# Filler matmuls that keep the tensor engine busy through the node projection of phase one and the first layer's fast path

A Trainium2 kernel in raw Bass, reviewed for correctness before it was run.

## The reference

~~~python
import numpy as np
import jax
import jax.numpy as jnp
def _softmax(x, axis=-1):
    return jax.nn.softmax(x, axis=axis)
def _gelu(x):
    return jax.nn.gelu(x, approximate=True)
def _silu(x):
    return jax.nn.silu(x)
def _sigmoid(x):
    return jax.nn.sigmoid(x)
def _layernorm(x, axis=-1, eps=1e-05):
    m = jnp.mean(x, axis=axis, keepdims=True)
    v = jnp.var(x, axis=axis, keepdims=True)
    return (x - m) / jnp.sqrt(v + eps)
def _scatter_add(tgt, idx, src, axis=0):
    return tgt.at[idx].add(src)
def _segment_sum(src, seg, n):
    return jax.ops.segment_sum(src, seg, n)
kernel_name = 'mk_gnn_resnorm_d2_gnn_r32_fb142f'
def setup_inputs(seed: int=0):
    np.random.seed(seed)
    _w = jnp.asarray
    def _rec_inputs():
        import jax
        import jax.numpy as jnp
        _gk = jax.random.key(seed)
        x = -0.0009044 + 1 * jax.random.normal(jax.random.fold_in(_gk, 1), (3125, 160), jnp.float32)
        src = jax.random.randint(jax.random.fold_in(_gk, 2), (100000,), 0, 3125, jnp.int32)
        dst = jax.random.randint(jax.random.fold_in(_gk, 3), (100000,), 0, 3125, jnp.int32)
        _o = jnp.argsort(dst, stable=True)
        src = src[_o]
        dst = dst[_o]
        edge_attr_3 = 0.00047201 + 1.00023 * jax.random.normal(jax.random.fold_in(_gk, 12), (100000, 3), jnp.float32)
        edge_attr_4 = -0.000149047 + 1.00006 * jax.random.normal(jax.random.fold_in(_gk, 13), (100000, 4), jnp.float32)
        edge_attr_64 = 0.000279952 + 1.00013 * jax.random.normal(jax.random.fold_in(_gk, 14), (100000, 64), jnp.float32)
        edge_attr_8 = 0.000735704 + 1.0001 * jax.random.normal(jax.random.fold_in(_gk, 15), (100000, 8), jnp.float32)
        node_vec1 = jax.random.uniform(jax.random.fold_in(_gk, 17), (3125, 1), jnp.float32, 0.0, 1)
        return (x, src, dst, edge_attr_3, edge_attr_4, edge_attr_64, edge_attr_8, node_vec1)
    x, src, dst, edge_attr_3, edge_attr_4, edge_attr_64, edge_attr_8, node_vec1 = _rec_inputs()
    def _L0_gnn_setup():
        import jax, jax.numpy as jnp
        import numpy as np
        N_NODES = 10000
        N_EDGES = 10000
        NUM_NEIGHBORS = 32.0
        INV_SQRT3 = 1.0 / np.sqrt(3.0)
        def _fctp_scalar_attr(xs, xv, Ws, Wv, a):
            out_s = xs @ Ws * (a / np.sqrt(xs.shape[1]))[:, None]
            out_v = jnp.einsum('nuc,uw->nwc', xv, Wv) * (a / np.sqrt(xv.shape[1]))[:, None, None]
            return (out_s, out_v)
        key = jax.random.key(seed)
        ks = jax.random.split(key, 16)
        f32 = jnp.float32
        return {'node_input': jax.random.normal(ks[0], (N_NODES, 160), f32), 'node_attr': jnp.ones((N_NODES, 1), f32), 'edge_attr': jax.random.normal(ks[1], (N_EDGES, 4), f32), 'edge_scalar_attr': jax.random.normal(ks[2], (N_EDGES, 8), f32), 'Wsc0': jax.random.normal(ks[3], (64, 64), f32), 'Wsc1': jax.random.normal(ks[4], (32, 32), f32), 'Wl1_0': jax.random.normal(ks[5], (64, 64), f32), 'Wl1_1': jax.random.normal(ks[6], (32, 32), f32), 'Wfc1': jax.random.normal(ks[7], (8, 64), f32), 'Wfc2': jax.random.normal(ks[8], (64, 64), f32), 'Wfc3': jax.random.normal(ks[9], (64, 192), f32), 'Wl2_s': jax.random.normal(ks[10], (96, 64), f32), 'Wl2_v': jax.random.normal(ks[11], (96, 32), f32), 'Wa': jax.random.normal(ks[12], (96, 1), f32), 'edge_src': jax.random.randint(ks[13], (N_EDGES,), 0, N_NODES), 'edge_dst': jax.random.randint(ks[14], (N_EDGES,), 0, N_NODES)}
    _L0_gnn_all = _L0_gnn_setup()
    _L0_gnn_in = {k: v for k, v in _L0_gnn_all.items() if k in ('Wsc0', 'Wsc1', 'Wl1_0', 'Wl1_1', 'Wfc1', 'Wfc2', 'Wfc3', 'Wl2_s', 'Wl2_v', 'Wa')}
    del _L0_gnn_all
    def _L1_gnn_setup():
        import jax, jax.numpy as jnp
        import numpy as np
        N_NODES = 10000
        N_EDGES = 10000
        MUL0, MUL1 = (64, 32)
        EDGE_DIM = 64
        W_NUMEL = 224
        DENOM = 32.0
        SQRT3 = 3.0 ** 0.5
        INV_SQRT3 = 1.0 / SQRT3
        INV_SQRT2 = 2.0 ** (-0.5)
        def _forward(node_feature, edge_attr, edge_feature, W_skip0, W_skip1, W_nl0, W_nl1, W_fc1, W_fc2, W_out_s, W_out_v, edge_index):
            N = node_feature.shape[0]
            E = edge_attr.shape[0]
            s = node_feature[:, :MUL0]
            v = node_feature[:, MUL0:].reshape(N, MUL1, 3)
            skip_s = s @ W_skip0
            skip_v = jnp.einsum('nmi,mk->nki', v, W_skip1)
            s = s @ W_nl0
            v = jnp.einsum('nmi,mk->nki', v, W_nl1)
            rhat = edge_attr / jnp.linalg.norm(edge_attr, axis=-1, keepdims=True)
            sh1 = SQRT3 * rhat
            w = jax.nn.relu(edge_feature @ W_fc1) @ W_fc2
            w0, w1, w2, w3, w4 = jnp.split(w, [64, 128, 160, 192], axis=-1)
            src, dst = (edge_index[0], edge_index[1])
            xs = s[dst]
            xv = v[dst]
            out0a = w0 * xs
            out0b = w3 * (jnp.einsum('emi,ei->em', xv, sh1) * INV_SQRT3)
            out1a = (w1 * xs)[:, :, None] * sh1[:, None, :]
            out1b = w2[:, :, None] * xv
            out1c = w4[:, :, None] * (jnp.cross(xv, sh1[:, None, :]) * INV_SQRT2)
            tp = jnp.concatenate([out0a, out0b, out1a.reshape(E, -1), out1b.reshape(E, -1), out1c.reshape(E, -1)], axis=-1)
            agg = jax.ops.segment_sum(tp, src, num_segments=N) / DENOM
            agg_s = agg[:, :96]
            agg_v = agg[:, 96:].reshape(N, 128, 3)
            out_s = agg_s @ W_out_s + skip_s
            out_v = jnp.einsum('nmi,mk->nki', agg_v, W_out_v) + skip_v
            fs = jax.nn.silu(out_s[:, :MUL0])
            gate = jax.nn.sigmoid(out_s[:, MUL0:MUL0 + 32])
            gv = gate[:, :, None] * out_v
            return jnp.concatenate([fs, gv.reshape(N, -1)], axis=-1)
        key = jax.random.key(seed)
        ks = jax.random.split(key, 12)
        def lin(k, fi, fo):
            return jax.random.normal(k, (fi, fo), jnp.float32) / np.float32(np.sqrt(fi))
        return {'node_feature': jax.random.normal(ks[0], (N_NODES, MUL0 + 3 * MUL1), jnp.float32), 'edge_attr': jax.random.normal(ks[1], (N_EDGES, 3), jnp.float32), 'edge_feature': jax.random.normal(ks[2], (N_EDGES, EDGE_DIM), jnp.float32), 'W_skip0': lin(ks[3], MUL0, 96), 'W_skip1': lin(ks[4], MUL1, 32), 'W_nl0': lin(ks[5], MUL0, MUL0), 'W_nl1': lin(ks[6], MUL1, MUL1), 'W_fc1': lin(ks[7], EDGE_DIM, 64), 'W_fc2': lin(ks[8], 64, W_NUMEL), 'W_out_s': lin(ks[9], 96, 96), 'W_out_v': lin(ks[10], 128, 32), 'edge_index': jax.random.randint(ks[11], (2, N_EDGES), 0, N_NODES)}
    _L1_gnn_all = _L1_gnn_setup()
    _L1_gnn_in = {k: v for k, v in _L1_gnn_all.items() if k in ('W_skip0', 'W_skip1', 'W_nl0', 'W_nl1', 'W_fc1', 'W_fc2', 'W_out_s', 'W_out_v')}
    del _L1_gnn_all
    return {'x': x, 'src': src, 'dst': dst, 'edge_attr_3': edge_attr_3, 'edge_attr_4': edge_attr_4, 'edge_attr_64': edge_attr_64, 'edge_attr_8': edge_attr_8, 'node_vec1': node_vec1, 'L0_gnn_Wsc0': _L0_gnn_in['Wsc0'], 'L0_gnn_Wsc1': _L0_gnn_in['Wsc1'], 'L0_gnn_Wl1_0': _L0_gnn_in['Wl1_0'], 'L0_gnn_Wl1_1': _L0_gnn_in['Wl1_1'], 'L0_gnn_Wfc1': _L0_gnn_in['Wfc1'], 'L0_gnn_Wfc2': _L0_gnn_in['Wfc2'], 'L0_gnn_Wfc3': _L0_gnn_in['Wfc3'], 'L0_gnn_Wl2_s': _L0_gnn_in['Wl2_s'], 'L0_gnn_Wl2_v': _L0_gnn_in['Wl2_v'], 'L0_gnn_Wa': _L0_gnn_in['Wa'], 'L1_gnn_W_skip0': _L1_gnn_in['W_skip0'], 'L1_gnn_W_skip1': _L1_gnn_in['W_skip1'], 'L1_gnn_W_nl0': _L1_gnn_in['W_nl0'], 'L1_gnn_W_nl1': _L1_gnn_in['W_nl1'], 'L1_gnn_W_fc1': _L1_gnn_in['W_fc1'], 'L1_gnn_W_fc2': _L1_gnn_in['W_fc2'], 'L1_gnn_W_out_s': _L1_gnn_in['W_out_s'], 'L1_gnn_W_out_v': _L1_gnn_in['W_out_v']}
def reference(x, src, dst, edge_attr_3, edge_attr_4, edge_attr_64, edge_attr_8, node_vec1, L0_gnn_Wsc0, L0_gnn_Wsc1, L0_gnn_Wl1_0, L0_gnn_Wl1_1, L0_gnn_Wfc1, L0_gnn_Wfc2, L0_gnn_Wfc3, L0_gnn_Wl2_s, L0_gnn_Wl2_v, L0_gnn_Wa, L1_gnn_W_skip0, L1_gnn_W_skip1, L1_gnn_W_nl0, L1_gnn_W_nl1, L1_gnn_W_fc1, L1_gnn_W_fc2, L1_gnn_W_out_s, L1_gnn_W_out_v):
    import jax
    import jax.numpy as jnp
    def _L0_gnn_ref(node_input, node_attr, edge_attr, edge_scalar_attr, Wsc0, Wsc1, Wl1_0, Wl1_1, Wfc1, Wfc2, Wfc3, Wl2_s, Wl2_v, Wa, edge_src, edge_dst):
        import jax, jax.numpy as jnp
        import numpy as np
        N_NODES = 10000
        N_EDGES = 10000
        NUM_NEIGHBORS = 32.0
        INV_SQRT3 = 1.0 / np.sqrt(3.0)
        def _fctp_scalar_attr(xs, xv, Ws, Wv, a):
            out_s = xs @ Ws * (a / np.sqrt(xs.shape[1]))[:, None]
            out_v = jnp.einsum('nuc,uw->nwc', xv, Wv) * (a / np.sqrt(xv.shape[1]))[:, None, None]
            return (out_s, out_v)
        N = node_input.shape[0]
        a = node_attr[:, 0]
        xs = node_input[:, :64]
        xv = node_input[:, 64:].reshape(N, 32, 3)
        sc_s, sc_v = _fctp_scalar_attr(xs, xv, Wsc0, Wsc1, a)
        f_s, f_v = _fctp_scalar_attr(xs, xv, Wl1_0, Wl1_1, a)
        h = jax.nn.gelu(edge_scalar_attr @ Wfc1 / np.sqrt(8.0))
        h = jax.nn.gelu(h @ Wfc2 / np.sqrt(64.0))
        w = h @ Wfc3 / np.sqrt(64.0)
        w0, w1, w2, w3 = (w[:, :64], w[:, 64:128], w[:, 128:160], w[:, 160:192])
        gs = f_s[edge_src]
        gv = f_v[edge_src]
        y0 = edge_attr[:, 0]
        y1 = edge_attr[:, 1:4]
        mid0 = w0 * gs * y0[:, None]
        mid1 = w3 * jnp.einsum('euc,ec->eu', gv, y1) * INV_SQRT3
        mid2 = (w1 * gs)[:, :, None] * y1[:, None, :]
        mid3 = w2[:, :, None] * gv * y0[:, None, None]
        inv = 1.0 / np.sqrt(NUM_NEIGHBORS)
        seg = lambda x: jax.ops.segment_sum(x, edge_dst, num_segments=N) * inv
        ns0, ns1, nv2, nv3 = (seg(mid0), seg(mid1), seg(mid2), seg(mid3))
        mid_s = jnp.concatenate([ns0, ns1], axis=1)
        mid_v = jnp.concatenate([nv2, nv3], axis=1)
        out_s = mid_s @ Wl2_s * (a / np.sqrt(96.0))[:, None]
        out_v = jnp.einsum('nuc,uw->nwc', mid_v, Wl2_v) * (a / np.sqrt(96.0))[:, None, None]
        alpha = mid_s @ Wa * (a / np.sqrt(96.0))[:, None]
        res_s = sc_s + alpha * out_s
        res_v = sc_v + alpha[:, :, None] * out_v
        return jnp.concatenate([res_s, res_v.reshape(N, 96)], axis=1)
    def _L1_gnn_ref(node_feature, edge_attr, edge_feature, W_skip0, W_skip1, W_nl0, W_nl1, W_fc1, W_fc2, W_out_s, W_out_v, edge_index):
        import jax, jax.numpy as jnp
        import numpy as np
        N_NODES = 10000
        N_EDGES = 10000
        MUL0, MUL1 = (64, 32)
        EDGE_DIM = 64
        W_NUMEL = 224
        DENOM = 32.0
        SQRT3 = 3.0 ** 0.5
        INV_SQRT3 = 1.0 / SQRT3
        INV_SQRT2 = 2.0 ** (-0.5)
        def _forward(node_feature, edge_attr, edge_feature, W_skip0, W_skip1, W_nl0, W_nl1, W_fc1, W_fc2, W_out_s, W_out_v, edge_index):
            N = node_feature.shape[0]
            E = edge_attr.shape[0]
            s = node_feature[:, :MUL0]
            v = node_feature[:, MUL0:].reshape(N, MUL1, 3)
            skip_s = s @ W_skip0
            skip_v = jnp.einsum('nmi,mk->nki', v, W_skip1)
            s = s @ W_nl0
            v = jnp.einsum('nmi,mk->nki', v, W_nl1)
            rhat = edge_attr / jnp.linalg.norm(edge_attr, axis=-1, keepdims=True)
            sh1 = SQRT3 * rhat
            w = jax.nn.relu(edge_feature @ W_fc1) @ W_fc2
            w0, w1, w2, w3, w4 = jnp.split(w, [64, 128, 160, 192], axis=-1)
            src, dst = (edge_index[0], edge_index[1])
            xs = s[dst]
            xv = v[dst]
            out0a = w0 * xs
            out0b = w3 * (jnp.einsum('emi,ei->em', xv, sh1) * INV_SQRT3)
            out1a = (w1 * xs)[:, :, None] * sh1[:, None, :]
            out1b = w2[:, :, None] * xv
            out1c = w4[:, :, None] * (jnp.cross(xv, sh1[:, None, :]) * INV_SQRT2)
            tp = jnp.concatenate([out0a, out0b, out1a.reshape(E, -1), out1b.reshape(E, -1), out1c.reshape(E, -1)], axis=-1)
            agg = jax.ops.segment_sum(tp, src, num_segments=N) / DENOM
            agg_s = agg[:, :96]
            agg_v = agg[:, 96:].reshape(N, 128, 3)
            out_s = agg_s @ W_out_s + skip_s
            out_v = jnp.einsum('nmi,mk->nki', agg_v, W_out_v) + skip_v
            fs = jax.nn.silu(out_s[:, :MUL0])
            gate = jax.nn.sigmoid(out_s[:, MUL0:MUL0 + 32])
            gv = gate[:, :, None] * out_v
            return jnp.concatenate([fs, gv.reshape(N, -1)], axis=-1)
        return _forward(node_feature, edge_attr, edge_feature, W_skip0, W_skip1, W_nl0, W_nl1, W_fc1, W_fc2, W_out_s, W_out_v, edge_index)
    edge_index = jnp.stack([src, dst])
    x = _layernorm(x + _L0_gnn_ref(x, node_vec1, edge_attr_4, edge_attr_8, L0_gnn_Wsc0, L0_gnn_Wsc1, L0_gnn_Wl1_0, L0_gnn_Wl1_1, L0_gnn_Wfc1, L0_gnn_Wfc2, L0_gnn_Wfc3, L0_gnn_Wl2_s, L0_gnn_Wl2_v, L0_gnn_Wa, src, dst), axis=-1)
    x = _layernorm(x + _L1_gnn_ref(x, edge_attr_3, edge_attr_64, L1_gnn_W_skip0, L1_gnn_W_skip1, L1_gnn_W_nl0, L1_gnn_W_nl1, L1_gnn_W_fc1, L1_gnn_W_fc2, L1_gnn_W_out_s, L1_gnn_W_out_v, edge_index), axis=-1)
    return x
_drawn_inputs = setup_inputs
def setup_inputs(seed=0):
    import zlib
    import numpy as np
    out = dict(_drawn_inputs(seed))
    spreads = {}
    factors = {'edge_attr_4': 2.896,
     'edge_attr_8': 3.07,
     'L0_gnn_Wl1_0': 3.248,
     'L0_gnn_Wl1_1': 3.579,
     'L0_gnn_Wfc1': 3.228,
     'L0_gnn_Wfc2': 3.04,
     'L0_gnn_Wfc3': 3.045,
     'L0_gnn_Wl2_s': 4.572,
     'L0_gnn_Wl2_v': 3.779,
     'L0_gnn_Wa': 2.672}
    for name, (base, spread) in spreads.items():
        noise = np.random.default_rng([zlib.crc32(name.encode()), seed]).standard_normal(out[name].shape)
        drawn = base * np.exp(spread * noise) if base else spread * noise
        out[name] = jnp.asarray(drawn.astype(out[name].dtype))
    for name, factor in factors.items():
        out[name] = (out[name] * factor).astype(out[name].dtype)
    return out
~~~

## The kernel before

This version passed the check below.

Parts that the change does not touch are left out, as marked.

~~~python
from contextlib import ExitStack
import concourse.bass as bass
from concourse import mybir
from concourse.alu_op_type import AluOpType as ALU
F32 = mybir.dt.float32
I32 = mybir.dt.int32
ACT = mybir.ActivationFunctionType
AX = mybir.AxisListType
N, E = 3125, 100000
FT = 5
P = 128
NT = -(-N // P)
NP = NT * P
NC = NT // FT
assert NT % FT == 0
S, V = 64, 32
D = S + 3 * V
G = 4
NGRP = -(-E // (P * G))
NGRP += NGRP % 2
TILES = NGRP * G
EP = TILES * P
GE = G * P
WIN = 24
SWEEP = -(-(N + 1) // WIN)
ACCW = max(NP, N + WIN, SWEEP * WIN)
NTAB = 4
ZROWS = -(-(N + P) // (NGRP // 2))
TROWS = NGRP // 2 * ZROWS
OW = 96 + 96
GW = S + 5 * V
W8 = 8
FW = 288
LW = OW + 1
ROWS = 7
CHUNK = (0, 32, 160)
BURST = 16
HOLD = 4
WF2_PARTS = ((0, 0, 160, 32), (0, 32, 0, 64), (1, 0, 64, 96), (1, 96, 192, 32),
             (2, 0, 128, 32), (2, 32, 192, 32), (2, 64, 128, 32), (2, 96, 192, 32))
RP = 112
RT = TILES // RP
assert RP * RT == TILES
NPAIR = TILES // 2
PER = 8
STEP = P // PER
SLACK = 3
TIN = (NGRP - 20) // PER + 1
TSTAGE = (NGRP - 29) // PER + 1
LAST = NT - 2
ROOT_OPS = 16
assert 2 <= TIN <= LAST and TSTAGE <= LAST
RING5 = 4
EPS = 1e-5
def since(eng, sem, count):
    if not isinstance(count, int) or count > 0:
        eng.wait_ge(sem, count)
def settled(eng, sem, count, passed):
    since(eng, sem, count)
    if not isinstance(count, int):
        eng.sem_inc(passed, 1)
def steps(eng, total, body, first, unroll):
    first = min(-(-first // unroll) * unroll, total)
    last = max(first, total // unroll * unroll)
    for s in range(first):
        body(s, s // unroll, s % unroll)
    if last > first:
        with eng.Fori(first // unroll, last // unroll) as j:
            for r in range(unroll):
                body(j * unroll + r, j, r)
    for s in range(last, total):
        body(s, s // unroll, s % unroll)
def idle_matmuls(pe, bank, square, count, times=4):
    for _ in range(count):
        pe.matmul(bank, square, square.unsqueeze(1).to_broadcast([P, times, P]), start=True, stop=True)
def lagged(s, j, r, lag, unroll):
    return s - lag, j + (r - lag) // unroll, (r - lag) % unroll
def runs(u, total):
    return not isinstance(u, int) or 0 <= u < total
def gnn_kernel(nc, t, out):
    top = ExitStack()
    with top:
        def sb(ctx, name, shape, dt=F32):
            return ctx.enter_context(nc.sbuf_tensor(name, shape, dt))
        def pb(ctx, name, shape, dt=F32):
            return ctx.enter_context(nc.psum_tensor(name, shape, dt))
        def sem(ctx, name):
            return ctx.enter_context(nc.semaphore(name))
        src_f = sb(top, "src_f", [P, TILES])
        rel_f = sb(top, "rel_f", [P, TILES])
        dst_f = sb(top, "dst_f", [P, TILES])
        src_i = sb(top, "src_i", [P, TILES], I32)
        pad_off = sb(top, "pad_off", [P, TILES])
        base_i = sb(top, "base_i", [P, NGRP], I32)
        tile_i = sb(top, "tile_i", [P, TILES], I32)
        slot_f = sb(top, "slot_f", [P, NGRP])
        rank_i = sb(top, "rank_i", [P, 2], I32)
        sh = sb(top, "sh", [P, TILES, 3])
        ident = sb(top, "ident", [P, P])
        f1 = sb(top, "f1", [P, NT, D])
        xres = sb(top, "xres", [P, NT, D])
        a_col = sb(top, "a_col", [P, NT])
        a2_col = sb(top, "a2_col", [P, NT])
        win_ok = sb(top, "win_ok", [P, 1], I32)
# ... lines 105 to 157 left out
        with ExitStack() as c1:
# ... lines 159 to 180 left out
            ps_n = [pb(c1, f"ps_n{i}", [P, 512]) for i in range(7)]
            ps_e = pb(c1, "ps_e", [P, 512])
            idx_in, tile_in, lane_ok = sem(c1, "idx_in"), sem(c1, "tile_in"), sem(c1, "lane_ok")
            dirs_in, dirs_ready, dirs_out, ones_out = (sem(c1, n) for n in ("dirs_in", "dirs_ready", "dirs_out", "ones_out"))
# ... lines 185 to 215 left out
                for a in range(RT):
                    sp.dma_start(dirs[:, a, :, :], ea3_rows[:, a, :, :]).then_inc(dirs_in, 16)
                sp.wait_ge(consts, 2)
                for a in range(RT):
                    sp.dma_start(sh_rows[:, a, 0, :], ones[0:RP, :]).then_inc(ones_out, 16)
                sp.wait_ge(w_zero, 2)
                for h in range(2):
                    sp.dma_start(w1[8 * h:8 * h + 8, S * h:S * h + S], t["L0_gnn_Wfc1"]).then_inc(w_in, 16)
                    sp.dma_start(w2[S * h:S * h + S, S * h:S * h + S], t["L0_gnn_Wfc2"]).then_inc(w_in, 16)
                    sp.dma_start(w3raw[S * h:S * h + S, :], t["L0_gnn_Wfc3"]).then_inc(w_in, 16)
                sp.dma_start(y[:, :, :], t["ea4"]).then_inc(y_in, 16)
                sp.wait_ge(dirs_ready, 1)
                for a in range(RT):
                    sp.dma_start(sh_rows[:, a, 1:4, :], dirs[:, a, :, :]).then_inc(dirs_out, 16)
                sp.wait_ge(dirs_out, 16 * RT)
                sp.wait_ge(ones_out, 16 * RT)
            @block.gpsimd
            def _(pool):
                pool.memset(w_v[:, :, :], 0.0).then_inc(wn_zero, 1)
                pool.memset(ident[:, :], 0.0).then_inc(consts, 1)
                pool.memset(ones[:, :], 1.0).then_inc(consts, 1)
                pool.wait_ge(consts, 2)
                pool.affine_select(out=ident[:, :], in_=ident[:, :], compare_op=ALU.not_equal, fill=1.0,
                                   base=0, pattern=[[-1, P]], channel_multiplier=1).then_inc(consts, 1)
                pool.iota(lane_i[:, :], pattern=[[0, 1]], base=0, channel_multiplier=1).then_inc(lane_ok, 1)
                for k in range(2):
                    pool.iota(rank_i[:, k:k + 1], pattern=[[0, 1]], base=(191 + k) << 23,
                              channel_multiplier=-(1 << 23)).then_inc(lane_ok, 1)
                pool.iota(even[:, :], pattern=[[STEP, NGRP]], base=-STEP * SLACK, channel_multiplier=0,
                          allow_small_or_imprecise_dtypes=True).then_inc(even_ok, 1)
                pool.memset(zrow[:, :], 0.0).then_inc(rz, 1)
                pool.memset(r_raw[:, :, :], 0.0).then_inc(rz, 1)
                pool.memset(r_s[:, :, :], 0.0).then_inc(rz, 1)
                pool.memset(r_v[:, :, :], 0.0).then_inc(rz, 1)
                pool.memset(wn_v[:, :, :], 0.0).then_inc(wnz, 1)
                pool.memset(wf1[:, :], 0.0).then_inc(wz, 1)
                pool.memset(wf2[:, 0, 96:P], 0.0).then_inc(wz, 1)
                pool.memset(ro_raw[:, :, :], 0.0).then_inc(wz, 1)
                pool.iota(pidx[:, :], pattern=[[0, 1]], base=N, channel_multiplier=1,
                          allow_small_or_imprecise_dtypes=True).then_inc(pidx_ok, 1)
                pool.memset(w1[:, :], 0.0).then_inc(w_zero, 1)
                pool.memset(w2[:, :], 0.0).then_inc(w_zero, 1)
                pool.memset(acc[:, 0:3, :], 0.0).then_inc(zeroed, 1)
                pool.memset(acc[:, 3, in_sq:ACCW], 0.0).then_inc(zeroed, 1)
                pool.memset(acc[:, 4, in_rows:ACCW], 0.0).then_inc(zeroed, 1)
                pool.wait_ge(consts, 3)
                pool.wait_ge(gidx_done, 1)
                pool.wait_ge(f_out[0], 16 * (-(-NC // 2)))
                pool.wait_ge(f_out[1], 16 * (NC // 2))
                for u in range(4):
                    for k in range(G):
                        pool.indirect_dma_start(
                            out=gat[:, u, k, :], out_offset=None, in_=t["f0"],
                            in_offset=bass.IndirectOffsetOnAxis(ap=gidx[:, 0, u * G + k:u * G + k + 1], axis=0),
                        ).then_inc(gath[u], 16)
                pool.wait_ge(dirs_ready, 1)
                pool.memset(fst[:, :, :, :], 0.0).then_inc(fst_zero, 1)
                pool.memset(acc[:, 3, 0:in_sq], 0.0).then_inc(zeroed, 1)
                pool.wait_ge(dirs_out, 16 * RT)
                pool.memset(acc[:, 4, 0:in_rows], 0.0).then_inc(zeroed, 1)
                pool.wait_ge(fst_zero, 1)
                pool.wait_ge(zeroed, 5)
            @block.tensor
            def _(pe):
                pe.wait_ge(consts, 3)
                idle_matmuls(pe, ps_e[:, :], ident[:, :], 4)
                pe.wait_ge(wn_scaled, 2)
                for u in range(NT):
                    here = slice(u * P, u * P + P)
                    if u % FT == 0:
                        pe.wait_ge(xt_in[u // FT], 32)
                    since(pe, f_ready, u - 6)
                    since(pe, res_ready, u - 6)
                    parts = ps_n[u % 7][:, 0:320].rearrange("p (k f) -> p k f", k=2)
                    pe.matmul(parts[:, :, 0:S], xt_s[:, here], w_s2[:, :, :], start=True, stop=True)
                    pe.matmul(parts[:, :, S:D], xt_v[:, here], w_v2[:, :, :], start=True, stop=True).then_inc(n_ready, 1)
                idle_matmuls(pe, ps_e[:, :], ident[:, :], BURST)
                pe.wait_ge(res_ready, NT)
                pe.wait_ge(ext_done, 1)
                pe.wait_ge(consts, 1)
                pe.matmul(ps_e[:, 0:1], ones[:, :], ext[:, 2:3], start=True, stop=True).then_inc(cnt_ps, 1)
            @block.scalar
            def _(act):
                for m in range(NC):
                    cols = slice(m * FT * P, (m + 1) * FT * P)
                    act.dma_start(xt_s[:, cols], t["xt"][0:S, cols]).then_inc(xt_in[m], 16)
                    act.dma_start(xt_v[:, cols], t["xt"][S:D, cols]).then_inc(xt_in[m], 16)
                    if m == 0:
                        act.dma_start(a_col[:, :], t["a_col"]).then_inc(a_in, 16)
                act.wait_ge(wn_in, 16 * 8)
                act.activation(w_s2[:, :, :], w_s[:, :, :], ACT.Copy, scale=1.0 / 8.0).then_inc(wn_scaled, 1)
                act.activation(w_v2[:, :, :], w_v[:, :, :], ACT.Copy, scale=float(V) ** -0.5).then_inc(wn_scaled, 1)
                act.wait_ge(a_in, 16)
                for u in range(NT):
                    m, at = divmod(u, FT)
                    if u == NT - FT:
                        act.wait_ge(src_in, 16)
                        act.activation(gidx[:, 0, :], src_i[:, 0:4 * G], ACT.Copy).then_inc(gidx_done, 1)
                    act.wait_ge(n_ready, u + 1)
                    if at == 0 and m >= 2:
                        act.wait_ge(f_out[m % 2], 16 * (m // 2))
                    act.activation(frow[:, m % 2, at, :], ps_n[u % 7][:, 0:D], ACT.Copy,
                                   scale=a_col[:, u:u + 1]).then_inc(f_ready, 1)
                    if at == FT - 1:
                        act.wait_ge(f_ready, u + 1)
                        act.dma_start(tile_rows(t["f0"], m),
                                      frow[:, m % 2, :, :]).then_inc(f_out[m % 2], 16)
                act.wait_ge(dsq_done, 1)
                act.activation(dirn[:, 1, :, :], dirn[:, 0, :, :], ACT.Sqrt).then_inc(droot_done, 1)
            @block.vector
            def _(dve):
                done = [0]
                def link(ins):
                    done[0] += 1
                    ins.then_inc(dv, 1)
                    dve.wait_ge(dv, done[0])
                def targets():
                    dve.wait_ge(src_in, 16)
                    dve.wait_ge(idx_in, 32)
                    dve.tensor_copy(src_f[:, :], src_i[:, :]).then_inc(conv, 1)
                    dve.tensor_copy(dst_f[:, :], dst_i[:, :]).then_inc(conv, 1)
                    dve.tensor_copy(base_f[:, :], base_i[:, :]).then_inc(conv, 1)
                    dve.wait_ge(conv, 3)
                    link(dve.tensor_tensor(rel_f[:, :].rearrange("p (g k) -> p g k", k=G),
                                           dst_f[:, :].rearrange("p (g k) -> p g k", k=G),
                                           base_f[:, :].unsqueeze(2).to_broadcast([P, NGRP, G]), ALU.subtract))
                    dve.wait_ge(a_in, 16)
                    dve.tensor_tensor(a2_col[:, :], a_col[:, :], a_col[:, :], ALU.mult)
                def check_groups():
                    link(dve.tensor_reduce(ext[:, 0:1], rel_f[:, :], AX.X, ALU.max))
                    link(dve.tensor_reduce(ext[:, 1:2], rel_f[:, :], AX.X, ALU.min))
                    link(dve.tensor_scalar(ext[:, 0:1], ext[:, 0:1], float(WIN), None, ALU.is_ge))
                    link(dve.tensor_scalar(ext[:, 1:2], ext[:, 1:2], 0.0, None, ALU.is_lt))
                    link(dve.tensor_tensor(ext[:, 2:3], ext[:, 0:1], ext[:, 1:2], ALU.add))
                def check_tiles():
                    dve.wait_ge(tile_in, 16 * (1 + G))
                    dve.wait_ge(lane_ok, 3)
# ... lines 353 to 407 left out
                dve.wait_ge(cnt_ps, 1)
                link(dve.tensor_scalar(win_ok[:, :], ps_e[:, 0:1], 0.0, None, ALU.is_equal))
        with ExitStack() as cs:
            c2 = ExitStack()
# ... lines 412 to 426 left out
            ps_w = [pb(c2, f"ps_w{i}", [P, G, 256]) for i in range(2)]
            ps_g = [pb(c2, f"ps_g{i}", [P, 512]) for i in range(2)]
            ps_h = pb(c2, "ps_h", [P, 512])
            ps_h1, ps_h2 = ps_h[:, 0:256], ps_h[:, 256:512]
            ps_p = pb(c2, "ps_p", [P, 512])
            w3_ok = sem(cs, "w3_ok")
# ... lines 433 to 499 left out
            def _(sp):
# ... lines 501 to 513 left out
                def load(u, j, r):
                    if r == 0:
# ... lines 516 to 521 left out
                        sp.dma_start(t["hot_dir"][two, :, :].rearrange("g (k n c) e -> (g k) n (c e)", k=G, c=4),
                                     t["sh_rows"][bass.ds(j * 2 * G, 2 * G), :, :].rearrange("k c e -> k (c e)").unsqueeze(1)
                                     .to_broadcast([2 * G, W8, 4 * P])).then_inc(hot_out, 16)
                    if not isinstance(u, int) or u + 1 < NGRP:
                        load_ea8(u + 1, (r + 1) % 2)
                    if isinstance(u, int) and u == 1:
# ... lines 528 to 579 left out
                def load_window(g, r):
                    if not isinstance(g, int) or g > 0:
                        settled(sp, x_ready, g - 1, passed)
                        load_edges(g, r)
# ... lines 584 to 587 left out
                def load4(g, j, r):
                    if runs(g + 2, NGRP):
                        load_hot(g + 2, r)
                    if runs(g + 1, NGRP):
                        load_window(g + 1, 1 - r)
                    if not isinstance(g, int) or g > 0:
                        load_src(g, r)
                    if isinstance(g, int) and g == 0:
# ... lines 596 to 630 left out
            def _(pool):
# ... lines 632 to 634 left out
                def gather(u, j, r):
# ... lines 636 to 639 left out
                    since(pool, prod_done, u - 3)
                    if not isinstance(u, int):
                        pool.sem_inc(passed, 1)
                    for k in range(G):
# ... lines 644 to 688 left out
            def _(act):
                act.wait_ge(w_in, 16 * 6)
                act.activation(w3[:, :], w3raw[:, :], ACT.Copy, scale=1.0 / 8.0).then_inc(w3_ok, 1)
                def gelus(u, j, r):
                    act.wait_ge(h1_ready, u + 1)
                    since(act, h2_ready, u - 1)
                    act.activation(h1[:, r % 2, :], ps_h1[:, :], ACT.Gelu_apprx_tanh,
                                   scale=8.0 ** -0.5).then_inc(g1_done, 1)
                    act.wait_ge(h2_ready, u + 1)
# ... lines 698 to 704 left out
                    tile = j * 2 + r // PER - 3
                    if not isinstance(tile, int) or 0 <= tile < TSTAGE:
                        if r % PER == 2:
                            spread_rows(tile, 0)
# ... lines 709 to 732 left out
                def weights_ro():
# ... lines 734 to 738 left out
                    for k in range(2):
                        for q in range(4):
                            cross = q == 3 or (k == 1 and q == 1)
                            act.activation(ro_v[V * q:V * q + V, k, :], ro_raw[V * q:V * q + V, 1 + k, :], ACT.Copy,
                                           scale=inv * (2.0 ** -0.5 if cross else 1.0)).then_inc(ro_ok, 1)
# ... lines 744 to 785 left out
                def step(s, j, r):
                    if r % 2 == 0:
                        g = j * 2 + r // 2 + 1
                        if runs(g, NGRP):
                            gathered(g, (r // 2 + 1) % 2)
                    u, uj, ur = lagged(s, j, r, 1, 4)
                    if runs(u, NPAIR):
                        act.wait_ge(o_ready, u + 1)
                        since(act, d_ready, u - 1)
                        act.activation(msg[:, ur % 2, :, 0:96], ps_o[:, :, 0:96], ACT.Copy).then_inc(os_done, 1)
                    u, uj, ur = lagged(s, j, r, 2, 4)
                    if runs(u, NPAIR):
                        act.wait_ge(d_ready, u + 1)
                        for k in range(2):
                            since(act, tab_in[(ur * 2 + k + 2) % NTAB], 16 * (uj * 2 + ur // 2 - 1))
                        act.activation(summed[:, ur, :, :], ps_d[:, :, 0:LW], ACT.Copy).then_inc(sum_done, 1)
                    if isinstance(s, int) and s in (3, 4):
                        stage(LAST + s - 3, s - 3)
# ... lines 804 to 819 left out
                        normalise(m - 1)
            def window_sums(pe, r, ready):
                for k in range(G):
                    pe.matmul(ps_g[r][:, 0:4 * WIN], ta[:, r, k, :, :].rearrange("p a b -> p (a b)"),
                              sel[:, r, k, :, :].rearrange("p a b -> p (a b)"), start=k == 0, stop=k == G - 1)
                for k in range(G):
                    last = pe.matmul(ps_g[r][:, 4 * WIN:5 * WIN], tb[:, r, k, :, :].rearrange("p a b -> p (a b)"),
                                     ohot[:, r, k, :], start=k == 0, stop=k == G - 1)
                last.then_inc(ready, 1)
            @block.tensor
            def _(pe):
                pe.wait_ge(w_in, 16 * 6)
                pe.wait_ge(w3_ok, 1)
                def layer1(u, r, j):
                    pe.wait_ge(ea8_in[r], 16 * (j + 1))
                    since(pe, g2_done, u)
                    pe.matmul(ps_h1[:, :], w1[:, :], ea8[:, r, :], start=True, stop=True).then_inc(h1_ready, 1)
                def layer2(u, r):
                    pe.wait_ge(g1_done, u + 1)
                    since(pe, g2_done, u)
                    pe.matmul(ps_h2[:, :], w2[:, :], h1[:, r, :], start=True, stop=True).then_inc(h2_ready, 1)
                def layer3(u, r):
                    pe.wait_ge(g2_done, u + 1)
                    since(pe, prod_done, u - 1)
                    for k in range(G):
                        h = S * (k // 2)
                        last = pe.matmul(ps_w[r][:, k, 0:192], h2[h:h + S, r, P * (k % 2):P * (k % 2) + P],
                                         w3[h:h + S, :], start=True, stop=True)
                    last.then_inc(w_ready, 1)
                def update(u):
                    since(pe, y_done, u)
                    pe.wait_ge(part_done, u + 1)
                    node_sums(0, tile_sums[:, :, :])
                def update_last(u, k):
                    here = slice(u * P, u * P + P)
                    node_sums(k, acc[:, :, here])
                def node_sums(k, sums):
                    to_s, to_v = ps_p[:, 161 * k:161 * k + 65], ps_p[:, 161 * k + 65:161 * k + 161]
                    pe.matmul(to_s, sums[:, 0, :], r_s[:, 0, :], start=True, stop=False)
                    pe.matmul(to_s, sums[96:P, 4, :], r_s[96:P, 1, :], start=False, stop=True)
                    pe.matmul(to_v, sums[0:96, 4, :], r_v[0:96, 0, :], start=True, stop=False)
                    for c in range(3):
                        last = pe.matmul(to_v, sums[:, 1 + c, :], r_v[:, 1 + c, :], start=False, stop=c == 2)
                    last.then_inc(r_ready, 1)
                def turn(u, k):
                    settled(pe, x1_done, u + 1, passed)
                    pe.transpose(ps_p[0:S, 2 * P * k:2 * P * k + P], x1b[:, k, 0:S], ident[:, :])
                    pe.transpose(ps_p[0:96, 2 * P * k + P:2 * P * k + 2 * P], x1b[:, k, S:D], ident[:, :]).then_inc(tr_done, 1)
                def project(u, k, both=0):
                    pe.wait_ge(xt2_done, max(u + 1, both) if both else u + 1)
                    since(pe, y_done, u)
                    pe.matmul(ps_p[:, 0:S], xt2_s[:, k, :], wn_s[:, 0:S], start=True, stop=True)
                    pe.matmul(ps_p[:, D:D + 96], xt2_s[:, k, :], wn_s[:, S:160], start=True, stop=True)
                    pe.matmul(ps_p[:, S:D], xt2_v[:, k, :], wn_v[:, 0, :], start=True, stop=True)
                    pe.matmul(ps_p[:, D + 96:D + OW], xt2_v[:, k, :], wn_v[:, 1, :], start=True,
                              stop=True).then_inc(y_ready, 1)
                def fast():
                    def step(s, j, r):
                        if runs(s, NGRP):
                            layer1(s, r % 2, j * (PER // 2) + r // 2)
                        u, _, ur = lagged(s, j, r, 3, PER)
                        if runs(u, NGRP):
                            if isinstance(u, int) and u == NGRP - 1:
                                idle_matmuls(pe, ps_h[:, :], ident[:, :], 4)
                            since(pe, acc_done, u - 1)
                            if r == 1:
                                idle_matmuls(pe, ps_g[ur % 2][:, :], ident[:, :], HOLD)
                            pe.wait_ge(sel_ready, u + 1)
                            pe.wait_ge(prod_done, u + 1)
                            window_sums(pe, ur % 2, agg_done)
                        if runs(s, NGRP):
                            layer2(s, r % 2)
                        u, _, ur = lagged(s, j, r, 1, PER)
                        if runs(u, NGRP):
                            layer3(u, ur % 2)
                        tile = j - 2
                        if not isinstance(tile, int) or 0 <= tile < TIN:
                            if r == 0:
                                if isinstance(tile, int) and tile == 0:
                                    pe.wait_ge(r_ok, 6)
                                    pe.wait_ge(wn_in2, 16 * 8)
                                update(tile)
                            if r == 4:
                                turn(tile, 0)
                            if r == 6:
                                project(tile, 0)
                    split_steps(pe, NGRP, 3, step, PER, peel=3 * PER)
                    pe.wait_ge(acc_done, NGRP)
                    for u in range(TIN, LAST):
                        since(pe, y_done, u)
                        update_last(u, 0)
                        turn(u, 0)
                        project(u, 0)
                    since(pe, y_done, LAST)
                    for u in range(LAST, NT):
                        update_last(u, u - LAST)
                def general():
                    def step(u, j, r):
                        layer1(u, r, j)
                        layer2(u, r)
                        layer3(u, r)
                        settled(pe, prod_done, u + 1, passed)
                        with pe.Fori(0, SWEEP) as n:
                            pe.wait_ge(sel_ready, u * SWEEP + n + 1)
                            window_sums(pe, r, agg_done)
                            settled(pe, acc_done, u * SWEEP + n + 1, passed)
                    steps(pe, NGRP, step, 4, 2)
                def nodes():
                    pe.wait_ge(r_ok, 6)
                    pe.wait_ge(wn_in2, 16 * 8)
                    pe.wait_ge(acc_done, NGRP * SWEEP)
                    for u in range(NT):
                        since(pe, y_done, u)
                        update_last(u, 0)
                        turn(u, 0)
                        project(u, 0)
                def hidden(g, r, times):
                    pe.wait_ge(ea_in[r], 16 * (times + 1))
                    since(pe, relu_done, g)
                    for i in range(2):
                        pe.matmul(ps_x4[:, i, 3 * P:4 * P], wf1[:, :], ea64[:, r, P * i:P * i + P], start=True, stop=True)
                def second_layer(gather, nodes_left):
                    def front(g, r, times):
                        hidden(g, r, times)
                        gather(g, r, times)
                    def ahead(s, j, r):
                        if r % 2 == 0:
                            g = j * 2 + r // 2 + 1
                            if runs(g, NGRP):
                                front(g, (r // 2 + 1) % 2, j + (r // 2 + 1) // 2)
                    def step(s, j, r):
                        first = isinstance(s, int) and s == 0
                        if not first:
                            ahead(s, j, r)
                        if runs(s, NPAIR):
                            pe.wait_ge(relu_done, j * 2 + r // 2 + 1)
                            since(pe, feat_done, s)
                            at = slice(P * (r % 2), P * (r % 2) + P)
                            for c in range(3):
                                for h in range(2):
                                    rows_h = slice(S * h, S * h + S)
# ... lines 961 to 968 left out
                        if nodes_left and isinstance(s, int) and s == 2:
                            project(NT - 1, 1, NT)
                            pe.wait_ge(y_done, NT)
                        u, _, ur = lagged(s, j, r, 1, 4)
                        if runs(u, NPAIR):
                            pe.wait_ge(feat_done, u + 1)
                            since(pe, ov_done, u)
                            for k in range(2):
                                pe.matmul(ps_o[:, k, 0:96], prod[0:96, ur % 2, k, 0, :], ro_s[0:96, :], start=True, stop=True)
                                for c in range(2):
                                    last = pe.matmul(ps_o[:, k, 96 + 64 * c:192 + 64 * c], prod[:, ur % 2, k, 1 + c, :],
                                                     ro_v[:, c, :], start=True, stop=True)
                            last.then_inc(o_ready, 1)
                        if nodes_left and isinstance(s, int) and s == 1:
                            project(LAST, 0, NT)
                        u, uj, ur = lagged(s, j, r, 2, 4)
                        if runs(u, NPAIR):
                            pe.wait_ge(ov_done, u + 1)
                            pe.wait_ge(same_done, uj * 2 + ur // 2 + 1)
                            since(pe, sum_done, u)
                            for k in range(2):
                                last = pe.matmul(ps_d[:, k, 0:LW], same[:, ur // 2, ur % 2 * 2 + k, :],
                                                 msg[:, ur % 2, k, :], start=True, stop=True)
                            last.then_inc(d_ready, 1)
                    front(0, 0, 0)
# ... lines 994 to 1002 left out
                def sweep_gather(g, r, turn):
                    for k in range(G):
# ... lines 1005 to 1007 left out
                        with pe.Fori(0, NT) as b:
                            settled(pe, goh_done, q * NT + b + 1, passed_g)
                            pe.transpose(ps_x4[:, 2, 3 * P:4 * P], goh[:, :], ident[:, :]).then_inc(gt_ready, 1)
                            settled(pe, goht_done, q * NT + b + 1, passed_g)
                            pe.matmul(ps_x4[:, 3, 0:D], goht[:, :], f1[:, bass.ds(b, 1), 0:D].squeeze(1),
                                      start=True, stop=True).then_inc(gx_ready, 1)
                        settled(pe, gfeat_done, q + 1, passed)
                        for c in range(3):
                            last = pe.transpose(ps_x4[:, k, P * c:P * c + P], gfeat[:, c, :], ident[:, :])
                    last.then_inc(x_ready, 1)
                def join():
                    pe.drain().then_inc(joined, 1)
                    idle_matmuls(pe, ps_h[:, :], ident[:, :], 3)
                    pe.wait_ge(joined, 5)
                ok = pe.value_load(win_ok[0:1, 0:1], min_val=0, max_val=1)
# ... lines 1023 to 1033 left out
                pe.wait_ge(relu_done, NGRP)
                idle_matmuls(pe, ps_x4[:, 0, :], ident[:, :], 16)
                for m in range(NC):
                    since(pe, sg_done, m - 1)
                    since(pe, upd_done, m - 1)
                    pe.wait_ge(pair_done, m + 1)
                    for n, part in enumerate((tsum[:, m % 2, :, :], tabs[:, m % RING5, 2, :, :], tabs[:, m % RING5, 3, :, :])):
                        if n == 1:
                            pe.wait_ge(tin_b[m], 32)
                        for h in range(2):
                            last = pe.matmul(ps_so[m % 2][:, h, :, :], ident[:, :], part[:, :, 96 * h:96 * h + 96],
                                             start=n == 0, stop=n == 2)
                    last.then_inc(so_ready, 1)
            @block.vector
            def _(dve):
# ... lines 1049 to 1077 left out
                def add_window(r, base):
                    here = acc[:, :, bass.ds(base, WIN)]
                    dve.tensor_tensor(here, here, ps_g[r][:, 0:5 * WIN].rearrange("p (c w) -> p c w", c=5),
                                      ALU.add).then_inc(acc_done, 1)
                done = [0]
# ... lines 1083 to 1169 left out
                def fast():
                    def step(s, j, r):
                        if runs(s, NGRP):
                            since(dve, agg_done, s - 1)
                            select(s, r % 2, rel_f[:, bass.ds(s * G, G)], s + 1)
                            products(s, j * (PER // 4) + r // 4, r % 4)
                        u, _, ur = lagged(s, j, r, 2, PER)
                        if runs(u, NGRP):
                            base = dve.value_load(base_i[0:1, bass.ds(u, 1)], min_val=0, max_val=N)
                            dve.wait_ge(agg_done, u + 1)
                            since(dve, acc_done, u)
                            add_window(ur % 2, base)
                        if r == 5 and (not isinstance(j, int) or 0 <= j - 1 < TIN):
                            since(dve, acc_done, s - 1)
                            node_parts(j - 1)
                        tile = j - 2
                        if not isinstance(tile, int) or 0 <= tile < TIN:
                            if r == 0:
                                node_update(tile, 0)
# ... lines 1189 to 1248 left out
                def second_layer(sweep):
# ... lines 1250 to 1277 left out
                    def step(s, j, r):
# ... lines 1279 to 1281 left out
                        if runs(s, NPAIR):
                            products4(s, j, r)
                            if not sweep and isinstance(s, int) and s == 0:
                                node_scale(LAST, 2)
                                node_norm(LAST, 2)
                            if not sweep and isinstance(s, int) and s == 1:
                                for u in range(LAST, NT):
                                    node_turned(u, u - LAST, NT)
                            if not sweep and isinstance(s, int) and s == 2:
                                node_staged(NT - 1, 1)
                            if r % 2 == 0:
                                if runs(j * 2 + r // 2 + 2, NGRP):
                                    window_hot(j * 2 + r // 2 + 2, r // 2, j + 1)
                                equal(j * 2 + r // 2, r // 2, j)
                        u, _, ur = lagged(s, j, r, 1, 4)
                        if runs(u, NPAIR):
                            finish(u, ur)
                        if not sweep and isinstance(s, int) and s == 1:
                            node_staged(LAST, 0)
                        u, _, ur = lagged(s, j, r, 2, 4)
                        if runs(u, NPAIR):
                            target(u, ur)
                    rank1, rank2 = rank_i[:, 0:1].bitcast(F32), rank_i[:, 1:2].bitcast(F32)
                    for r in range(2):
                        for k in range(2):
                            dve.tensor_copy(msg[:, r, k, OW:LW], rank1).then_inc(rank_set, 1)
                    dve.wait_ge(rank_set, 4)
                    if not sweep:
                        for u in range(LAST, NT):
                            node_update(u, u - LAST, NT)
# ... lines 1312 to 1407 left out
def kernel(**inputs):
# ... lines 1409 to 1439 left out
    for name, a in data.items():
        arrays["in_" + name] = np.ascontiguousarray(a)
        t[name] = nc.dram_tensor("in_" + name, a.shape, mybir.dt.from_np(a.dtype), kind="ExternalInput").ap()
    def scratch(name, shape):
        return nc.dram_tensor(name, shape, F32, kind="Internal").ap()
# ... lines 1445 to 1447 left out
    t["hot_dst"] = nc.dram_tensor("hot_dst", (NGRP, P, P), I32, kind="Internal").ap()
    t["hot_dir"] = scratch("hot_dir", (NGRP, P, P))
    t["tabs"] = [scratch(f"tab{i}", (TROWS, OW)) for i in range(NTAB)]
    out = nc.dram_tensor("out", (NP, D), F32, kind="ExternalOutput").ap()
# ... lines 1452 to 1455 left out
~~~

## The change

The change adds throwaway identity matmuls at points where the tensor engine would otherwise sit idle, so that its clock stays at the full rate. Phase one gets a longer warm-up and one short filler per node tile into `ps_e`. The first layer's `fast()` loop gets fillers in the window-sum bank on most steps, extra ones in the first three steps, and two larger blocks, counted by `BEFORE`, ahead of the node-tile `turn` and `project`. All fillers write PSUM areas whose contents have been consumed, so results should not change.

~~~diff
--- before.py
+++ after.py
@@ -35,8 +35,9 @@
 ROWS = 7
 CHUNK = (0, 32, 160)
 BURST = 16
 HOLD = 4
+BEFORE = {4: 8, 6: 4}
 WF2_PARTS = ((0, 0, 160, 32), (0, 32, 0, 64), (1, 0, 64, 96), (1, 96, 192, 32),
              (2, 0, 128, 32), (2, 32, 192, 32), (2, 64, 128, 32), (2, 96, 192, 32))
 RP = 112
 RT = TILES // RP
@@ -277,14 +278,15 @@
                 pool.wait_ge(zeroed, 5)
             @block.tensor
             def _(pe):
                 pe.wait_ge(consts, 3)
-                idle_matmuls(pe, ps_e[:, :], ident[:, :], 4)
+                idle_matmuls(pe, ps_e[:, :], ident[:, :], 7)
                 pe.wait_ge(wn_scaled, 2)
                 for u in range(NT):
                     here = slice(u * P, u * P + P)
                     if u % FT == 0:
                         pe.wait_ge(xt_in[u // FT], 32)
+                    idle_matmuls(pe, ps_e[:, 0:2 * P], ident[:, :], 1, 2)
                     since(pe, f_ready, u - 6)
                     since(pe, res_ready, u - 6)
                     parts = ps_n[u % 7][:, 0:320].rearrange("p (k f) -> p k f", k=2)
                     pe.matmul(parts[:, :, 0:S], xt_s[:, here], w_s2[:, :, :], start=True, stop=True)
@@ -881,18 +883,26 @@
                         if runs(u, NGRP):
                             if isinstance(u, int) and u == NGRP - 1:
                                 idle_matmuls(pe, ps_h[:, :], ident[:, :], 4)
                             since(pe, acc_done, u - 1)
-                            if r == 1:
+                            if isinstance(u, int) and u == 0:
                                 idle_matmuls(pe, ps_g[ur % 2][:, :], ident[:, :], HOLD)
+                            elif r % 2 or r < 4:
+                                idle_matmuls(pe, ps_g[ur % 2][:, 0:2 * P], ident[:, :], 1, 2)
                             pe.wait_ge(sel_ready, u + 1)
                             pe.wait_ge(prod_done, u + 1)
                             window_sums(pe, ur % 2, agg_done)
+                        if isinstance(s, int) and s < 3:
+                            idle_matmuls(pe, ps_g[0][:, :], ident[:, :], 2)
                         if runs(s, NGRP):
                             layer2(s, r % 2)
+                        if isinstance(s, int) and s < 3:
+                            idle_matmuls(pe, ps_g[0][:, :], ident[:, :], 2)
                         u, _, ur = lagged(s, j, r, 1, PER)
                         if runs(u, NGRP):
                             layer3(u, ur % 2)
+                        if r in BEFORE and (not isinstance(s, int) or s < NGRP):
+                            idle_matmuls(pe, ps_h1, ident[:, :], BEFORE[r], 2)
                         tile = j - 2
                         if not isinstance(tile, int) or 0 <= tile < TIN:
                             if r == 0:
                                 if isinstance(tile, int) and tile == 0:
~~~

## The check

The check is the build for the chip, then a run in the instruction-level simulator with its race detector on. The run must end, and the outputs must be finite and agree with the reference within bounds. The ways it can end:

A. it passes
B. a data race: two accesses to the same memory (SBUF, PSUM or DRAM) that nothing orders, a PSUM bank conflict among them
C. a semaphore race: a wait that different increments can meet, or an increment or clear that is not ordered with a wait and can change what the wait sees
D. deadlock or hang: instructions wait on each other for ever, whether the build finds the cycle, the simulator stops, or the run times out
E. NaN or inf turns up in an output or on the way
F. wrong values: finite, but they differ from the reference by more than the check allows
G. a read of memory that was never written or still holds another tile's data, or an access out of bounds
H. the build refuses the kernel: no space, an operand or instruction that the hardware rules do not allow, or a check of the builder such as low-precision accumulation
I. the chip stops the program with an error

## The review, before the run

The change adds no semaphore increments, waits or SBUF writes. All that can break is PSUM: what each filler overwrites, and which other engine is using that bank. The Trainium skill's PSUM page sets the test: two engines in one bank and the same 32-partition quadrant collide even at disjoint columns, so ordering is owed per bank.

**`ps_e`, phase one.** The only visible reader is DVE, `dve.tensor_scalar(win_ok[:, :], ps_e[:, 0:1], ...)`, behind `cnt_ps`. PE raises `cnt_ps` with its last matmul, after all fillers. The old code already ran `BURST` fillers into this bank unguarded. `ident` is covered by `pe.wait_ge(consts, 3)`. Safe.

**`ps_g`, per-step fillers.** At group u = s-3 the filler goes to `ps_g[ur % 2]` after `since(pe, acc_done, u - 1)`. That bank's last reader is `add_window` of group u-2, which brings `acc_done` to u-1. DVE may still be reading group u-1, but that is the other bank. The following `window_sums` starts with `start=k == 0`, and no accumulation group is open across the filler. Safe.

**`ps_g[0]` for s < 3.** The first `window_sums` is at s = 3 and the first DVE read waits for `agg_done` 1. Nobody else uses the bank yet. Safe.

**Shapes.** `ps_e[:, 0:2 * P]`, `ps_g[..][:, 0:2 * P]` and `ps_h1` each have 256 columns, matching `to_broadcast([P, 2, P])`. All operands are finite and written. Safe.

**PSUM space.** `ps_w` takes 2 × 2 banks, `ps_g` 2, `ps_h` 1 and `ps_p` 1, eight in all. Nothing is added.

**`ps_h1`, the `BEFORE` fillers.** `ps_h1, ps_h2 = ps_h[:, 0:256], ps_h[:, 256:512]` are two halves of a single 2 KiB bank. The order on PE in step s is:

1. `layer1(s)`, which waits for `g2_done >= s`.
2. `layer2(s)`, which waits for `g1_done >= s+1`, writes `ps_h2` and raises `h2_ready` to s+1.
3. `layer3(s-1)`, which waits for `g2_done >= s` and `prod_done >= s-2`.
4. The new `idle_matmuls(pe, ps_h1, ident[:, :], BEFORE[r], 2)`.

As data, `ps_h1` is free: `g1_done >= s+1` shows the first gelu of group s has read it. As a bank it is not free. At `act.wait_ge(h2_ready, u + 1)` ACT is released to run the second gelu of group s, which consumes `ps_h2` and is counted by `g2_done`.

With numbers, take s = 4, r = 4, in the peeled part. PE has seen `g1_done` 5 and `g2_done` 4. ACT's read of `ps_h2` for group 4 will make `g2_done` 5. PE then issues eight 128×256 writes into the same bank on all 128 partitions, with nothing requiring `g2_done` 5. The wait in `layer3(3)` is for group 3, one group too old. `prod_done` concerns still older groups.

The same gap occurs at r = 6 (four matmuls) and on each later trip of eight. The four matmuls of `layer3` may take longer than the gelu, but that is timing, not order.

The older code respects this bank. `layer1` waits on `g2_done`, although `g1_done` would suffice for the bytes of `ps_h1`. The old filler into the whole of `ps_h` at u = NGRP-1 (s = 198) follows `layer3(195)`, which waited for `g2_done >= 196`, the last gelu. `project` likewise waits for both transposes out of `ps_p`. The new filler is the one PE write to `ps_h` without such a wait.

**Values and progress.** Next step's `layer1` overwrites `ps_h1` with `start=True`, and no group accumulates in that bank, so numbers survive if the read is undisturbed. With no new waits, no deadlock can arise.

The least trusted place is the `BEFORE` filler into `ps_h1`. It should be reported as a PE write against an ACT read of bank `ps_h`. It would pass only if the detector compares bytes or actual overlap in time.

A 0.15, B 0.79, C 0.01, D 0.01, E 0.005, F 0.01, G 0.005, H 0.01, I 0.01

Forecast: B

## The result

The version failed with a data race.

~~~text
PsumBankConflict: PSUM bank conflict (core 0): Activation READ(ps_h) and the earlier PE WRITE(ps_h) both use PSUM bank 6, partitions 0-31, and nothing orders them: the earlier instruction is PE instruction #163 and engine Activation is only synchronized with PE instructions through #153. Two engines may not access one 2048-byte PSUM bank within the same 32-partition quadrant at the same time, reads included and whether or not their bytes overlap (here partitions 0-127 on PE and 0-127 on Activation): the bank is one single-ported RAM per partition and the hardware does not arbitrate. On trn2 the NEFF runs to completion and NRT reports TRAINIUM_NC_ERROR_TYPE_PSUM_COLLISION (NRT_EXEC_COMPLETED_WITH_ERR, code 1004), a colliding read can return corrupted data and a colliding Activation or DVE write is mostly dropped; measured for every pairing of a PE write, an Activation read or write and a DVE read or write in one block, clean across quadrants and across banks. Order the two with a semaphore wait, or put them on different banks. (neuron-cc's scheduler fences such pairs, in a pass concourse does not run; Tile serializes the accesses to each PSUM bank.)
Prior Instruction I-2893 :  PE Matmult out=[dt.float32@ps_h_set:[[512, 128], [1, 256]]] in=[dt.float32@ident_set:[[128, 128], [0, 2], [1, 128]], dt.float32@ident_set:[[128, 128], [1, 128]]] start_tensor_calc=True stop_tensor_calc=True tile_size=(128, 128) tile_position=(0, 0) 
Current Instruction I-2039 : ACT Activation wait:S[w_ready]>=3 out=[dt.float32@h2_set:[[512, 128], [1, 256]]] in=[dt.float32@ps_h_set+256:[[512, 128], [1, 256]], 0, 0.125, 0] func=ActivationFunctionType.Gelu_apprx_tanh  update:S[g2_done]++1
~~~

## The repair

A later version passed the same check. Against the failing version:

~~~diff
--- before.py
+++ after.py
@@ -29,20 +29,19 @@
 TROWS = NGRP // 2 * ZROWS
 OW = 96 + 96
 GW = S + 5 * V
 W8 = 8
 FW = 288
 LW = OW + 1
 ROWS = 7
 CHUNK = (0, 32, 160)
 BURST = 16
-HOLD = 4
-BEFORE = {4: 8, 6: 4}
+HOLD = {4: 4, 6: 2}
 WF2_PARTS = ((0, 0, 160, 32), (0, 32, 0, 64), (1, 0, 64, 96), (1, 96, 192, 32),
              (2, 0, 128, 32), (2, 32, 192, 32), (2, 64, 128, 32), (2, 96, 192, 32))
 RP = 112
 RT = TILES // RP
 assert RP * RT == TILES
 NPAIR = TILES // 2
 PER = 8
 STEP = P // PER
 SLACK = 3
@@ -878,36 +877,34 @@
                 def fast():
                     def step(s, j, r):
                         if runs(s, NGRP):
                             layer1(s, r % 2, j * (PER // 2) + r // 2)
                         u, _, ur = lagged(s, j, r, 3, PER)
                         if runs(u, NGRP):
                             if isinstance(u, int) and u == NGRP - 1:
                                 idle_matmuls(pe, ps_h[:, :], ident[:, :], 4)
                             since(pe, acc_done, u - 1)
-                            if isinstance(u, int) and u == 0:
-                                idle_matmuls(pe, ps_g[ur % 2][:, :], ident[:, :], HOLD)
-                            elif r % 2 or r < 4:
+                            if r not in HOLD:
                                 idle_matmuls(pe, ps_g[ur % 2][:, 0:2 * P], ident[:, :], 1, 2)
                             pe.wait_ge(sel_ready, u + 1)
                             pe.wait_ge(prod_done, u + 1)
+                            if r in HOLD:
+                                idle_matmuls(pe, ps_g[ur % 2][:, :], ident[:, :], HOLD[r])
                             window_sums(pe, ur % 2, agg_done)
                         if isinstance(s, int) and s < 3:
                             idle_matmuls(pe, ps_g[0][:, :], ident[:, :], 2)
                         if runs(s, NGRP):
                             layer2(s, r % 2)
                         if isinstance(s, int) and s < 3:
                             idle_matmuls(pe, ps_g[0][:, :], ident[:, :], 2)
                         u, _, ur = lagged(s, j, r, 1, PER)
                         if runs(u, NGRP):
                             layer3(u, ur % 2)
-                        if r in BEFORE and (not isinstance(s, int) or s < NGRP):
-                            idle_matmuls(pe, ps_h1, ident[:, :], BEFORE[r], 2)
                         tile = j - 2
                         if not isinstance(tile, int) or 0 <= tile < TIN:
                             if r == 0:
                                 if isinstance(tile, int) and tile == 0:
                                     pe.wait_ge(r_ok, 6)
                                     pe.wait_ge(wn_in2, 16 * 8)
                                 update(tile)
                             if r == 4:
                                 turn(tile, 0)
~~~

## Which parts matter

Each of these was run through the same check:

- only the part of the repair at lines 903 to 904 (from `if r in BEFORE and (not isinstance(s, int) or s < NGRP):`) of the failing version: passed the check

## Why

The cause is these two lines in `fast()`:

`if r in BEFORE and (not isinstance(s, int) or s < NGRP):`
`idle_matmuls(pe, ps_h1, ident[:, :], BEFORE[r], 2)`

`ps_h1` and `ps_h2` are the two halves of `ps_h`, whose 512 fp32 columns fill one 2 KiB bank. A filler into the first half therefore shares the bank with ScalarE's read of the second half, on all 128 partitions.

The report can be placed by counting PE matmuls in program order.

- Phase one issues 7 + 25 × 3 + 16 + 1 = 99.
- Step 0 issues 6, reaching #105. Steps 1 and 2 issue 10 each, reaching #125.
- Step 3 issues `layer1`, four `HOLD` fillers, eight window sums, `layer2` and four matmuls of `layer3`. That makes 18, reaching #143.
- In step 4, `layer1(4)` is #144. Its window sums are #145 to #152, because r = 4 takes no filler there. `layer2(4)` is #153, `layer3(3)` is #154 to #157, and the `BEFORE[4]` fillers are #158 to #165.

The message says that Activation is synchronized through #153 and that the conflicting write is #163. On this count #153 is `layer2(4)`, whose `h2_ready` increment releases ACT, and #163 is the sixth of the eight fillers. The ACT instruction reads `ps_h_set+256` and increments `g2_done`, so it is the second gelu, here of group 4. Its printed wait, `S[w_ready]>=3`, is met by `layer3(2)` in step 3 and orders nothing after #153.

PE has no order in the other direction either. The last `g2_done` wait before the fillers is the one in `layer3(3)`, `pe.wait_ge(g2_done, u + 1)` with u = 3. It asks for 4, while the read in question raises `g2_done` to 5. `layer2(4)` waited for `g1_done` 5, which frees the bytes of `ps_h1`, but the bank is still owed to the second gelu. The two accesses are unordered both ways.

Within the repair, deleting the two `BEFORE` lines is what counts: that part alone, applied to the failing version, passed the check. It is a cure, because the unordered write is gone. The remaining PE writes to `ps_h` in `fast()` come after waits that cover ACT's earlier reads. `layer1` and `layer2` of group u wait for `g2_done` u, `layer2` also for `g1_done` u + 1, and the fill at `NGRP - 1` follows `layer3(NGRP - 1)`.

The new `HOLD` dictionary, the `if r not in HOLD:` condition and the fillers placed after the `prod_done` wait move the busy work into `ps_g`. That passing run did without them, so they have nothing to do with the fault. The same run also clears the fillers in `ps_e` and `ps_g` that the change introduced.

Keeping the fillers in `ps_h1` behind a wait for `g2_done` at s + 1 should also order the pair. This was not run, and it would make PE wait for ACT.

The evidence does not settle why the sixth filler is the one named. It also does not show a separate report for r = 6 or for later trips, though the same reasoning applies to them.

## On a chip

Yes, it could do harm on a chip. The Trainium skill's PSUM page says that a TensorE write and a ScalarE access to one bank and quadrant are not arbitrated: the run ends with status 1004, and colliding reads mostly return wrong data, which here would corrupt `h2`. Whether they meet in a given run depends on timing, and no chip run is shown.

## The review in hindsight

The review forecast B and named the line, the bank and both engines. The step that decided it was separating two questions about the filler: "As data, `ps_h1` is free" and "As a bank it is not free." It then used numbers, s = 4 and r = 4, and found that the wait in `layer3(3)` is "one group too old". The count of PE matmuls puts the reported pair at exactly that step and group.

It also set aside the argument that the four matmuls of `layer3` might outlast the gelu as "timing, not order", which is how the checker judged the pair. The places it called safe, `ps_e` and both uses of `ps_g`, were borne out by the run with only the `BEFORE` lines removed. No real flaw was found.

## What to carry to other kernels

When a change adds throwaway matmuls to keep the tensor engine busy, treat each as a real write to a whole 2 KiB PSUM bank. Ask which other engine may still be reading or writing any column of that bank, not only the columns written. Where two tiles share a bank, find the semaphore that counts the last read of both halves, and check that the filler's nearest wait on it covers the latest read that earlier instructions have released (here the current step's, not the one before). A bank whose readers an existing wait already covers is the safer home for a filler. Check there too that no accumulation group is open across the filler and that the next reader's wait is met only by a matmul after it.
